# A change to a kernel

A Trainium2 kernel in raw Bass. Each change is traced through the code before it is run; then its result is given, and at the end why.

## The inputs

The reference program's inputs, by name, type and shape:

~~~text
x: float32 [32, 32, 128]
itok_B_0_63: int32 [32]
L0_cond_W: float32 [64, 128, 128]
L0_cond_b: float32 [64, 128]
L0_ffn_router_weight: float32 [8, 128]
L0_ffn_router_bias: float32 [8]
L0_ffn_gate_up_proj: float32 [8, 512, 128]
L0_ffn_gate_up_proj_bias: float32 [8, 512]
L0_ffn_down_proj: float32 [8, 128, 256]
L0_ffn_down_proj_bias: float32 [8, 128]
~~~

## The kernel

This version passes the check below.

~~~python
import concourse.bass as bass
from concourse import mybir
from contextlib import ExitStack
F32 = mybir.dt.float32
F32R = mybir.dt.float32r
BF16 = mybir.dt.bfloat16
I32 = mybir.dt.int32
ALU = mybir.AluOpType
ACT = mybir.ActivationFunctionType
AX_X = mybir.AxisListType.X
P = 128
ALPHA = 1.702
LIMIT = 7.0
TOP_K = 4
WARM_UP = 12
PE_AHEAD = 2
ACT_AHEAD = 1
def adaln_moe_ffn_kernel(
    nc: bass.Bass,
    x_t: bass.AP,
    cat_ids: bass.AP,
    cond_w: bass.AP,
    params: bass.AP,
    gate_up_w: bass.AP,
    down_w: bass.AP,
    out_t: bass.AP,
):
    D, N = x_t.shape
    C = cond_w.shape[0]
    B = cat_ids.shape[1]
    S = N // B
    E = gate_up_w.shape[0]
    I2 = gate_up_w.shape[2]
    KT = I2 // 2 // P
    J = 2 * KT
    HALF = 512
    NH = N // HALF
    BH = HALF // S
    T = N // P
    TH = T // NH
    Q = NH * KT
    QUARTER = HALF // 2
    QUARTERS = N // QUARTER
    BQ = QUARTER // S
    SHARE = [{"sp": 4, "act": 2, "pool": 2}, {"sp": 2, "act": 2, "pool": 4},
             {"sp": 4, "act": 0, "pool": 4}, {"sp": 4, "act": 0, "pool": 4}]
    QUEUES = ("sp", "act", "pool")
    PIECES = [(0, HALF), (HALF, QUARTER), (HALF + QUARTER, QUARTER)]
    GROUPS = 2
    assert D == P and N == NH * HALF and NH == 2 and KT == 2 and E % 2 == 0 and E >= 6 and QUARTERS == len(SHARE)
    def of(e, times, plus=0):
        if isinstance(e, int):
            return times * e + plus
        k, c = e
        return k * (2 * times) + (times * c + plus)
    def after(e, more):
        return e + more if isinstance(e, int) else (e[0], e[1] + more)
    with ExitStack() as ctx:
        def sb(name, shape, dt=F32):
            return ctx.enter_context(nc.sbuf_tensor(name, shape, dt))
        def pb(name, shape):
            return ctx.enter_context(nc.psum_tensor(name, shape, F32))
        def sem(name):
            return ctx.enter_context(nc.semaphore(name))
        y = sb("y", [P, N])
        w_sel = sb("w_sel", [P, B, D])
        cat_bc = sb("cat_bc", [C, B], I32)
        cat_f = sb("cat_f", [C, B])
        onehot = sb("onehot", [C, B])
        prm = sb("prm", [P, params.shape[1]])
        idle = sb("idle", [P, HALF], BF16)
        act_bias = sb("act_bias", [P, E, J])
        bias_now = sb("bias_now", [P, 2, J])
        h = sb("h", [P, N])
        h_hi = sb("h_hi", [P, N], F32R)
        h_lo = sb("h_lo", [P, N], F32R)
        gu_raw = sb("gu_raw", [P, 2, I2])
        gu_hi = [sb(f"gu_hi{i}", [P, I2], F32R) for i in range(2)]
        gu_lo = [sb(f"gu_lo{i}", [P, I2], F32R) for i in range(2)]
        dn = [sb(f"dn{i}", [P, KT * D]) for i in range(2)]
        dn_hi = [sb(f"dn_hi{i}", [P, D], F32R) for i in range(2)]
        dn_lo = [sb(f"dn_lo{i}", [P, D], F32R) for i in range(2)]
        gate = sb("gate", [P, 2, HALF])
        up = sb("up", [P, 2, HALF])
        z = sb("z", [P, 2, Q, HALF])
        z_hi = [sb(f"z_hi{half}", [P, HALF], F32R) for half in range(NH)]
        z_lo = [sb(f"z_lo{half}", [P, HALF], F32R) for half in range(NH)]
        scaled = sb("scaled", [P, NH, HALF])
        lg = sb("lg", [P, NH, TH, E])
        gap = sb("gap", [P, TH, E, E])
        before = sb("before", [P, TH, E, E])
        rank = sb("rank", [P, TH, E])
        top = sb("top", [P, TH])
        shifted = sb("shifted", [P, NH, TH, E])
        minus_one = sb("minus_one", [P, 1])
        table_probe = sb("table_probe", [P, 1])
        silu_s = sb("silu_s", [P, NH, TH, E])
        rest = sb("rest", [P, TH, E])
        inv_rest = sb("inv_rest", [P, TH, E])
        expd = sb("expd", [P, TH, E])
        kept = sb("kept", [P, TH, E])
        denom = sb("denom", [P, TH])
        rdenom = sb("rdenom", [P, TH])
        comb = sb("comb", [P, NH, TH, E])
        comb_t = sb("comb_t", [E, N])
        comb_bc = sb("comb_bc", [P, E, N])
        gate_ps = pb("gate_ps", [P, 2, HALF])
        up_ps = pb("up_ps", [P, 2, HALF])
        down_ps = pb("down_ps", [P, NH, HALF])
        misc_ps = pb("misc_ps", [P, 2, HALF])
        lg_ps = misc_ps[:, 0, 0:TH * E].rearrange("p (t e) -> p t e", e=E)
        cuts = [0]
        for width in (E, E * J, E, E, D, P, E * E, 1):
            cuts.append(cuts[-1] + width)
        router_w, gub, dnb, rb, cond_b, ident, least_gap, row_no = (
            prm[:, a:b] for a, b in zip(cuts, cuts[1:]))
        gub = gub.rearrange("p (e j) -> p e j", j=J)
        cond_b = cond_b[0:C, :]
        least_gap = least_gap.rearrange("p (e j) -> p e j", e=E)
        row_no = row_no[0:C, :]
        x_loaded = [sem(f"x_loaded{i}") for i in range(NH)]
        w_loaded = [sem(f"w_loaded{i}") for i in range(QUARTERS * GROUPS)]
        w_loaded_pool = [sem(f"w_loaded_pool{i}") for i in range(QUARTERS * GROUPS)]
        prm_loaded = sem("prm_loaded")
        cat_loaded = sem("cat_loaded")
        gu_loaded = [sem(f"gu_loaded{i}") for i in range(2)]
        dn_loaded = [sem(f"dn_loaded{i}") for i in range(2)]
        comb_loaded = [[sem(f"comb_loaded{half}_{i}") for i in range(2)] for half in range(NH)]
        out_stored = sem("out_stored")
        idle_ready = sem("idle_ready")
        minus_one_ready = sem("minus_one_ready")
        onehot_ready = sem("onehot_ready")
        biases_ready = sem("biases_ready")
        hps_ready = sem("hps_ready")
        hi_ready = sem("hi_ready")
        lo_ready = sem("lo_ready")
        logits_ready = sem("logits_ready")
        shifted_ready = sem("shifted_ready")
        silu_ready = sem("silu_ready")
        rank_ready = sem("rank_ready")
        comb_ready = sem("comb_ready")
        combt_ready = sem("combt_ready")
        combt_copied = sem("combt_copied")
        bias_placed = sem("bias_placed")
        w_hi_ready = sem("w_hi_ready")
        w_lo_ready = sem("w_lo_ready")
        dn_hi_ready = sem("dn_hi_ready")
        dn_lo_ready = sem("dn_lo_ready")
        z_hi_ready = sem("z_hi_ready")
        z_lo_ready = sem("z_lo_ready")
        gate_ready = sem("gate_ready")
        up_ready = sem("up_ready")
        gate_done = sem("gate_done")
        up_done = sem("up_done")
        up_clamped = sem("up_clamped")
        z_done = sem("z_done")
        down_step = sem("down_step")
        down_read = [sem(f"down_read{half}") for half in range(NH)]
        y_added = sem("y_added")
        pool_added = sem("pool_added")
        dve_step = sem("dve_step")
        block = ctx.enter_context(nc.Block())
        def batches(t, queue, g):
            first = t * BQ + sum(SHARE[t][other] for other in QUEUES[:QUEUES.index(queue)])
            count = SHARE[t][queue] // GROUPS
            return range(first + g * count, first + (g + 1) * count)
        def id_registers(engine, queue):
            return [[engine.alloc_register(f"{queue}_id{t}_{i}") for i in range(SHARE[t][queue])]
                    for t in range(QUARTERS)]
        def load_ids(engine, regs, t, queue):
            first, count = batches(t, queue, 0)[0], SHARE[t][queue]
            for i in range(0, count, 4):
                engine.load(regs[t][i:i + 4], cat_ids[0:1, first + i:first + min(i + 4, count)])
        def gather(engine, regs, t, queue, loaded):
            for g in range(GROUPS):
                for b in batches(t, queue, g):
                    c = engine.snap(regs[t][b - batches(t, queue, 0)[0]], min_val=0, max_val=C - 1)
                    engine.dma_start(w_sel[:, b:b + 1, :],
                                     cond_w[bass.ds(c, 1), :, :].rearrange("c d k -> d c k")
                                     ).then_inc(loaded[t * GROUPS + g], 16)
        def load_down(engine, e, slot):
            engine.dma_start(dn[slot][:, :], down_w[bass.ds(of(e, 1), 1), :, :].rearrange("e p n -> p (e n)")
                             ).then_inc(dn_loaded[slot], 16)
        def add(engine, half, first=0, count=HALF):
            cols = slice(half * HALF + first, half * HALF + first + count)
            return engine.tensor_tensor(y[:, cols], y[:, cols], scaled[:, half, first:first + count], ALU.add)
        def store(engine, piece):
            first, count = PIECES[piece]
            if piece == 0:
                engine.wait_ge(pool_added, 3)
            else:
                engine.wait_ge(y_added, NH * (E - 2) + piece)
            engine.dma_start(out_t[:, first:first + count], y[:, first:first + count]).then_inc(out_stored, 16)
        @block.sync
        def _(sp):
            regs = id_registers(sp, "sp")
            def load_gate_up(e, slot):
                sp.dma_start(gu_raw[:, slot, :],
                             gate_up_w[bass.ds(of(e, 1), 1), :, :].rearrange("e d j -> d (e j)")
                             ).then_inc(gu_loaded[slot], 16)
            def load_comb(e, half):
                sl = slice(half * HALF, (half + 1) * HALF)
                sp.dma_start(comb_bc[:, e, sl], comb_t[e:e + 1, sl].unsqueeze(1).to_broadcast([1, P, HALF])
                             ).then_inc(comb_loaded[half][e % 2], 16)
            sp.dma_start(prm[:, :], params).then_inc(prm_loaded, 16)
            load_ids(sp, regs, 0, "sp")
            load_ids(sp, regs, 1, "sp")
            gather(sp, regs, 0, "sp", w_loaded)
            load_gate_up(0, 0)
            gather(sp, regs, 1, "sp", w_loaded)
            load_ids(sp, regs, 2, "sp")
            load_ids(sp, regs, 3, "sp")
            gather(sp, regs, 2, "sp", w_loaded)
            gather(sp, regs, 3, "sp", w_loaded)
            load_gate_up(1, 1)
            load_down(sp, 0, 0)
            load_down(sp, 1, 1)
            def reload_gate_up(e):
                sp.wait_ge(w_lo_ready, e - 1)
                load_gate_up(e, e % 2)
            reload_gate_up(2)
            reload_gate_up(3)
            for half in range(NH):
                sp.wait_ge(combt_copied, half + 1)
                load_comb(0, half)
                load_comb(1, half)
            reload_gate_up(4)
            for e in range(2, E):
                for half in range(NH):
                    sp.wait_ge(comb_loaded[half][e % 2], 16 * (e // 2))
                    load_comb(e, half)
            for e in range(5, E):
                reload_gate_up(e)
            store(sp, 0)
            store(sp, 2)
            sp.wait_ge(out_stored, 16 * len(PIECES))
        def split_hi(act, e, slot):
            act.wait_ge(gu_loaded[slot], of(e, 8, 16 - 8 * slot))
            nc.scalar.copy(gu_hi[slot][:, :], gu_raw[:, slot, :]).then_inc(w_hi_ready, 1)
            nc.scalar.copy(bias_now[:, slot, :], act_bias[:, bass.ds(of(e, 1), 1), :].rearrange("p e j -> p (e j)")
                           ).then_inc(bias_placed, 1)
        @block.scalar
        def _(act):
            regs = id_registers(act, "act")
            act.dma_start(y[:, 0:HALF], x_t[:, 0:HALF]).then_inc(x_loaded[0], 16)
            load_ids(act, regs, 0, "act")
            gather(act, regs, 0, "act", w_loaded)
            load_ids(act, regs, 1, "act")
            gather(act, regs, 1, "act", w_loaded)
            act.wait_ge(minus_one_ready, 1)
            nc.scalar.activation(table_probe[:, :], minus_one[:, :], ACT.Silu)
            act.dma_start(y[:, HALF:N], x_t[:, HALF:N]).then_inc(x_loaded[1], 16)
            def copy_h(t):
                sl = slice(t * QUARTER, (t + 1) * QUARTER)
                act.wait_ge(hps_ready, t + 1)
                nc.scalar.copy(h_hi[:, sl], down_ps[:, t % 2, 0:QUARTER]).then_inc(hi_ready, 1)
                nc.scalar.copy(h[:, sl], down_ps[:, t % 2, 0:QUARTER]).then_inc(down_read[t % 2], 1)
            def down_upper(e, slot):
                act.wait_ge(dn_loaded[slot], of(e, 8, 16 - 8 * slot))
                nc.scalar.copy(dn_hi[slot][:, :], dn[slot][:, (KT - 1) * D:KT * D]).then_inc(dn_hi_ready, 1)
            def z_upper(e, slot, half):
                q = half * KT + KT - 1
                act.wait_ge(z_done, of(e, Q, q + 1))
                if e != 0:
                    act.wait_ge(down_step, of(e, Q, q + 1 - Q))
                nc.scalar.copy(z_hi[half][:, :], z[:, slot, q, :]).then_inc(z_hi_ready, 1)
            def router_silu(half):
                act.wait_ge(shifted_ready, half + 1)
                nc.scalar.activation(silu_s[:, half], shifted[:, half], ACT.Silu, bias=minus_one[:, 0:1]
                                     ).then_inc(silu_ready, 1)
            def copy_comb(half):
                act.wait_ge(combt_ready, half + 1)
                nc.scalar.copy(comb_t[:, half * HALF:(half + 1) * HALF], misc_ps[0:E, 1 - half, :]
                               ).then_inc(combt_copied, 1)
            def gate_of(e, slot, q):
                if q == 0:
                    act.wait_ge(bias_placed, of(e, 1, 1))
                act.wait_ge(gate_ready, of(e, Q, q + 1))
                if e != 0 or q >= 2:
                    act.wait_ge(z_done, of(e, Q, q - 1))
                nc.scalar.activation(gate[:, q % 2, :], gate_ps[:, q % 2, :], ACT.Silu,
                                     bias=bias_now[:, slot, q % KT:q % KT + 1], scale=ALPHA).then_inc(gate_done, 1)
            def up_of(e, slot, q):
                act.wait_ge(up_ready, of(e, Q, q + 1))
                nc.scalar.activation(up[:, q % 2, :], up_ps[:, q % 2, :], ACT.Identity,
                                     bias=bias_now[:, slot, KT + q % KT:KT + q % KT + 1], scale=1.0 / ALPHA).then_inc(up_done, 1)
            def pair(e, slot, q):
                gate_of(e, slot, q)
                up_of(e, slot, q)
            act.wait_ge(biases_ready, 2)
            split_hi(act, 0, 0)
            copy_h(0)
            copy_h(1)
            pair(0, 0, 0)
            pair(0, 0, 1)
            router_silu(0)
            split_hi(act, 1, 1)
            copy_h(2)
            copy_h(3)
            copy_comb(0)
            pair(0, 0, 2)
            router_silu(1)
            pair(0, 0, 3)
            down_upper(0, 0)
            def pairs(e, slot, qs):
                for q in qs:
                    pair(e, slot, q)
                    if q == 1:
                        split_hi(act, after(e, 1), 1 - slot)
                        z_upper(after(e, -1), 1 - slot, 1)
                    if q == 3:
                        z_upper(e, slot, 0)
                    if q == 0:
                        act.wait_ge(down_step, of(e, Q, -Q))
                        load_down(act, e, slot)
                    if q == 2:
                        down_upper(e, slot)
            copy_comb(1)
            for q in range(ACT_AHEAD):
                pair(1, 1, q)
            with act.Fori(0, E // 2 - 1) as k:
                for slot in (1, 0):
                    e = (k, 2 - slot)
                    pairs(e, slot, range(ACT_AHEAD, Q))
                    pairs(after(e, 1), 1 - slot, range(ACT_AHEAD))
            for q in range(ACT_AHEAD, Q):
                pair(E - 1, 1, q)
            store(act, 1)
        @block.vector
        def _(dve):
            steps = [0]
            def link(ins):
                steps[0] += 1
                ins.then_inc(dve_step, 1)
                dve.wait_ge(dve_step, steps[0])
            def bc(ap):
                return ap.unsqueeze(2).to_broadcast([P, TH, E])
            nc.vector.memset(idle[:, :], 0.0).then_inc(idle_ready, 1)
            nc.vector.memset(minus_one[:, :], -1.0).then_inc(minus_one_ready, 1)
            dve.wait_ge(cat_loaded, 16)
            link(nc.vector.tensor_copy(cat_f[:, :], cat_bc[:, :]))
            dve.wait_ge(prm_loaded, 16)
            nc.vector.tensor_scalar(onehot[:, :], cat_f[:, :], row_no, None, ALU.is_equal).then_inc(onehot_ready, 1)
            nc.vector.tensor_scalar(act_bias[:, :, 0:KT], gub[:, :, 0:KT], ALPHA, None, ALU.mult).then_inc(biases_ready, 1)
            nc.vector.tensor_scalar(act_bias[:, :, KT:J], gub[:, :, KT:J], 1.0, 1.0 / ALPHA, ALU.add, ALU.mult).then_inc(biases_ready, 1)
            def split_lo(e, slot):
                dve.wait_ge(w_hi_ready, of(e, 1, 1))
                nc.vector.tensor_tensor(gu_lo[slot][:, :], gu_raw[:, slot, :], gu_hi[slot][:, :].bitcast(F32),
                                        ALU.subtract).then_inc(w_lo_ready, 1)
            def h_rest(t):
                sl = slice(t * QUARTER, (t + 1) * QUARTER)
                dve.wait_ge(hi_ready, t + 1)
                dve.wait_ge(down_read[t % 2], t // 2 + 1)
                nc.vector.tensor_tensor(h_lo[:, sl], h[:, sl], h_hi[:, sl].bitcast(F32),
                                        ALU.subtract).then_inc(lo_ready, 1)
            def router(half):
                own_lg, s = lg[:, half], shifted[:, half]
                dve.wait_ge(logits_ready, half + 1)
                link(nc.vector.tensor_tensor(own_lg, lg_ps, rb.unsqueeze(1).to_broadcast([P, TH, E]), ALU.add))
                link(nc.vector.tensor_reduce(top[:, :], own_lg, AX_X, ALU.max))
                nc.vector.tensor_tensor(s, own_lg, bc(top[:, :]), ALU.subtract).then_inc(shifted_ready, 1)
                link(nc.vector.tensor_tensor(gap[:, :, :, :], own_lg.unsqueeze(2).to_broadcast([P, TH, E, E]),
                                             own_lg.unsqueeze(3).to_broadcast([P, TH, E, E]), ALU.subtract))
                link(nc.vector.tensor_tensor(before[:, :, :, :], gap[:, :, :, :],
                                             least_gap.unsqueeze(1).to_broadcast([P, TH, E, E]), ALU.is_ge))
                nc.vector.tensor_reduce(rank[:, :, :], before[:, :, :, :], AX_X, ALU.add).then_inc(rank_ready, 1)
                dve.wait_ge(silu_ready, half + 1)
                link(nc.vector.scalar_tensor_tensor(rest[:, :, :], s, -1.0, silu_s[:, half], ALU.add, ALU.subtract))
                link(nc.vector.reciprocal(inv_rest[:, :, :], rest[:, :, :]))
                link(nc.vector.tensor_tensor(expd[:, :, :], silu_s[:, half], inv_rest[:, :, :], ALU.mult))
                dve.wait_ge(rank_ready, half + 1)
                link(nc.vector.scalar_tensor_tensor(kept[:, :, :], rank[:, :, :], float(TOP_K), expd[:, :, :],
                                                    ALU.is_lt, ALU.mult))
                link(nc.vector.tensor_reduce(denom[:, :], kept[:, :, :], AX_X, ALU.add))
                link(nc.vector.reciprocal(rdenom[:, :], denom[:, :]))
                nc.vector.tensor_tensor(comb[:, half], kept[:, :, :], bc(rdenom[:, :]), ALU.mult
                                        ).then_inc(comb_ready, 1)
            def clamp(e, q):
                dve.wait_ge(up_done, of(e, Q, q + 1))
                nc.vector.tensor_scalar(up[:, q % 2, :], up[:, q % 2, :], (1.0 - LIMIT) / ALPHA,
                                        (1.0 + LIMIT) / ALPHA, ALU.max, ALU.min).then_inc(up_clamped, 1)
            def activate(e, slot, q):
                dve.wait_ge(gate_done, of(e, Q, q + 1))
                dve.wait_ge(up_clamped, of(e, Q, q + 1))
                nc.vector.scalar_tensor_tensor(z[:, slot, q, :], gate[:, q % 2, :], SILU_AT_LIMIT,
                                               up[:, q % 2, :], ALU.min, ALU.mult).then_inc(z_done, 1)
            def pair(e, slot, q):
                clamp(e, q)
                activate(e, slot, q)
            def z_lower(e, slot, half):
                dve.wait_ge(z_hi_ready, of(e, NH, half))
                nc.vector.tensor_tensor(z_lo[half][:, :], z[:, slot, half * KT + KT - 1, :],
                                        z_hi[half][:, :].bitcast(F32), ALU.subtract).then_inc(z_lo_ready, 1)
            def weight(e, half, first=0, count=HALF):
                cols = slice(half * HALF + first, half * HALF + first + count)
                return nc.vector.scalar_tensor_tensor(
                    scaled[:, half, first:first + count], down_ps[:, half, first:first + count],
                    dnb[:, bass.ds(of(e, 1), 1)],
                    comb_bc[:, bass.ds(of(e, 1), 1), cols].rearrange("p e n -> p (e n)"),
                    ALU.add, ALU.mult)
            def weight_half(e, slot, half):
                dve.wait_ge(comb_loaded[half][slot], of(e, 8, 16 - 8 * slot))
                dve.wait_ge(down_step, of(e, Q, KT * (half + 1)))
                weight(e, half).then_inc(down_read[half], 1)
            def add_half(e, half):
                dve.wait_ge(down_read[half], of(e, 1, 3))
                add(nc.vector, half).then_inc(y_added, 1)
            split_lo(0, 0)
            h_rest(0)
            h_rest(1)
            pair(0, 0, 0)
            router(0)
            h_rest(2)
            h_rest(3)
            pair(0, 0, 1)
            split_lo(1, 1)
            router(1)
            pair(0, 0, 2)
            pair(0, 0, 3)
            def step(e, slot, last=False):
                before, its_slot = after(e, -1), 1 - slot
                clamp(e, 0)
                activate(e, slot, 0)
                clamp(e, 1)
                if not last:
                    z_lower(before, its_slot, 1)
                activate(e, slot, 1)
                weight_half(before, its_slot, 0)
                clamp(e, 2)
                if not last:
                    add_half(before, 0)
                activate(e, slot, 2)
                clamp(e, 3)
                if not last:
                    z_lower(e, slot, 0)
                weight_half(before, its_slot, 1)
                activate(e, slot, 3)
                if not last:
                    add_half(before, 1)
            with dve.Fori(0, E // 2 - 1) as k:
                step((k, 1), 1)
                step((k, 2), 0)
            step(E - 1, 1, last=True)
            dve.wait_ge(pool_added, 1)
            weight_half(E - 1, 1, 0)
            dve.wait_ge(comb_loaded[1][1], 16 * (E // 2))
            dve.wait_ge(down_step, E * Q)
            dve.wait_ge(pool_added, 2)
            for piece in range(2):
                weight(E - 1, 1, piece * QUARTER, QUARTER).then_inc(down_read[1], 1)
            for piece in range(2):
                dve.wait_ge(down_read[1], E + 2 + piece)
                add(nc.vector, 1, piece * QUARTER, QUARTER).then_inc(y_added, 1)
        @block.gpsimd
        def _(pool):
            regs = id_registers(pool, "pool")
            pool.dma_start(cat_bc[:, :], cat_ids.partition_broadcast(C)).then_inc(cat_loaded, 16)
            for t in range(QUARTERS):
                load_ids(pool, regs, t, "pool")
                gather(pool, regs, t, "pool", w_loaded_pool)
            def down_lower(e, slot):
                pool.wait_ge(dn_hi_ready, of(e, 1, 1))
                nc.gpsimd.tensor_tensor(dn_lo[slot][:, :], dn[slot][:, (KT - 1) * D:KT * D],
                                        dn_hi[slot][:, :].bitcast(F32), ALU.subtract).then_inc(dn_lo_ready, 1)
            def split_lo(e, slot):
                pool.wait_ge(w_hi_ready, of(e, 1, 1))
                nc.gpsimd.tensor_tensor(gu_lo[slot][:, :], gu_raw[:, slot, :], gu_hi[slot][:, :].bitcast(F32),
                                        ALU.subtract).then_inc(w_lo_ready, 1)
            down_lower(0, 0)
            with pool.Fori(0, E // 2 - 1) as k:
                for slot in (1, 0):
                    e = (k, 2 - slot)
                    split_lo(after(e, 1), 1 - slot)
                    down_lower(e, slot)
            pool.wait_ge(y_added, NH * (E - 2))
            for e, half in ((E - 2, 0), (E - 2, 1), (E - 1, 0)):
                pool.wait_ge(down_read[half], e + 3)
                if e == E - 1:
                    pool.wait_ge(pool_added, 2)
                add(nc.gpsimd, half).then_inc(pool_added, 1)
        @block.tensor
        def _(pe):
            def stay_warm(count):
                for _ in range(count):
                    nc.tensor.matmul(misc_ps[:, 1, :], idle[:, 0:P], idle[:, :], start=True, stop=True)
            def condition_bias(t):
                if t >= 2:
                    pe.wait_ge(down_read[t % 2], t // 2)
                hots = onehot[:, t * BQ:(t + 1) * BQ].unsqueeze(2).to_broadcast([C, BQ, S])
                nc.tensor.matmul(down_ps[:, t % 2, 0:QUARTER], cond_b, hots, start=True, stop=False)
                pe.wait_ge(x_loaded[t // 2], 16)
            def condition(t, g):
                pool_count = SHARE[t]["pool"] // GROUPS
                pe.wait_ge(w_loaded[t * GROUPS + g], 16 * (BQ // GROUPS - pool_count))
                pe.wait_ge(w_loaded_pool[t * GROUPS + g], 16 * pool_count)
                for queue in QUEUES:
                    for b in batches(t, queue, g):
                        at = (b - t * BQ) * S
                        last = nc.tensor.matmul(down_ps[:, t % 2, at:at + S], w_sel[:, b, :],
                                                y[:, b * S:(b + 1) * S], start=False, stop=(b == (t + 1) * BQ - 1))
                if g == GROUPS - 1:
                    last.then_inc(hps_ready, 1)
            def logits(t):
                half = t // 2
                if t == 2:
                    pe.wait_ge(shifted_ready, 1)
                pe.wait_ge(down_read[t % 2], half + 1)
                for i in range(QUARTER // P):
                    at = t * QUARTER + i * P
                    last = nc.tensor.matmul(lg_ps[:, (at - half * HALF) // P, :], h[:, at:at + P], router_w,
                                            start=True, stop=True)
                if t % 2 == 1:
                    last.then_inc(logits_ready, 1)
            def transpose_comb(half):
                pe.wait_ge(comb_ready, half + 1)
                for t in range(TH):
                    last = nc.tensor.transpose(misc_ps[0:E, 1 - half, t * P:(t + 1) * P], comb[:, half, t, :], ident)
                last.then_inc(combt_ready, 1)
            def product(ps, slot, tile, first, count, wait_lo=None):
                js = slice(tile * P, (tile + 1) * P)
                ns = slice(first, first + count)
                nc.tensor.matmul(ps, gu_lo[slot][:, js], h_hi[:, ns], start=True, stop=False)
                nc.tensor.matmul(ps, gu_hi[slot][:, js], h_hi[:, ns], start=False, stop=False)
                if wait_lo is not None:
                    pe.wait_ge(lo_ready, wait_lo)
                return nc.tensor.matmul(ps, gu_hi[slot][:, js], h_lo[:, ns], start=False, stop=True)
            def quarter_pair(t, q):
                pe.wait_ge(hi_ready, t + 1)
                cols = slice(t * QUARTER, (t + 1) * QUARTER)
                gate = product(gate_ps[:, q, cols], 0, q, t * QUARTER, QUARTER, t + 1)
                up = product(up_ps[:, q, cols], 0, KT + q, t * QUARTER, QUARTER)
                if t == 1:
                    gate.then_inc(gate_ready, 1)
                    up.then_inc(up_ready, 1)
            def gate_of(e, slot, q, wait_lo=None):
                pe.wait_ge(gate_done, of(e, Q, q - 1))
                product(gate_ps[:, q % 2, :], slot, q % KT, q // KT * HALF, HALF, wait_lo).then_inc(gate_ready, 1)
            def up_of(e, slot, q):
                pe.wait_ge(up_done, of(e, Q, q - 1))
                product(up_ps[:, q % 2, :], slot, KT + q % KT, q // KT * HALF, HALF).then_inc(up_ready, 1)
            def down(e, slot, q, split=True):
                half, tile = q // KT, q % KT
                if tile == 0:
                    pe.wait_ge(down_read[half], of(e, 1, 2))
                ps = down_ps[:, half, :]
                if split and tile == KT - 1:
                    pe.wait_ge(dn_lo_ready, of(e, 1, 1))
                    pe.wait_ge(z_lo_ready, of(e, NH, half))
                    nc.tensor.matmul(ps, dn_lo[slot][:, :], z_hi[half][:, :], start=False, stop=False)
                    nc.tensor.matmul(ps, dn_hi[slot][:, :], z_hi[half][:, :], start=False, stop=False)
                    last = nc.tensor.matmul(ps, dn_hi[slot][:, :], z_lo[half][:, :], start=False, stop=True)
                else:
                    pe.wait_ge(z_done, of(e, Q, q + 1))
                    last = nc.tensor.matmul(ps, dn[slot][:, tile * D:(tile + 1) * D], z[:, slot, q, :],
                                            start=(tile == 0), stop=(tile == KT - 1))
                last.then_inc(down_step, 1)
            def weights_ready(e):
                pe.wait_ge(w_lo_ready, of(e, 1, 1))
            pe.wait_ge(idle_ready, 1)
            stay_warm(WARM_UP)
            pe.wait_ge(prm_loaded, 16)
            pe.wait_ge(onehot_ready, 1)
            condition_bias(0)
            stay_warm(2)
            condition(0, 0)
            stay_warm(3)
            condition(0, 1)
            condition_bias(1)
            stay_warm(3)
            condition(1, 0)
            weights_ready(0)
            quarter_pair(0, 0)
            condition(1, 1)
            quarter_pair(0, 1)
            logits(0)
            quarter_pair(1, 0)
            quarter_pair(1, 1)
            logits(1)
            condition_bias(2)
            condition(2, 0)
            stay_warm(1)
            condition(2, 1)
            condition_bias(3)
            condition(3, 0)
            stay_warm(1)
            condition(3, 1)
            logits(2)
            transpose_comb(0)
            logits(3)
            pe.wait_ge(hi_ready, QUARTERS)
            for q in range(2, Q):
                gate_of(0, 0, q, QUARTERS)
                up_of(0, 0, q)
            def products(e, slot, q, split=True):
                if q == 0:
                    weights_ready(e)
                gate_of(e, slot, q)
                up_of(e, slot, q)
                if q == 0:
                    pe.wait_ge(dn_loaded[1 - slot], of(after(e, -1), 8, 16 - 8 * (1 - slot)))
                down(after(e, -1), 1 - slot, q, split)
            products(1, 1, 0)
            transpose_comb(1)
            products(1, 1, 1, split=False)
            with pe.Fori(0, E // 2 - 1) as k:
                for slot in (1, 0):
                    e = (k, 2 - slot)
                    for q in range(PE_AHEAD, Q):
                        products(e, slot, q)
                    for q in range(PE_AHEAD):
                        products(after(e, 1), 1 - slot, q)
            for q in range(PE_AHEAD, Q):
                products(E - 1, 1, q, split=False)
            pe.wait_ge(dn_loaded[1], 8 * (E - 2) + 16)
            for q in range(Q):
                down(E - 1, 1, q, split=False)
def _silu_at_limit():
    import math
    a = ALPHA * LIMIT
    return a / (1.0 + math.exp(-a))
SILU_AT_LIMIT = _silu_at_limit()
def kernel(x, itok_B_0_63, L0_cond_W, L0_cond_b, L0_ffn_router_weight, L0_ffn_router_bias,
           L0_ffn_gate_up_proj, L0_ffn_gate_up_proj_bias, L0_ffn_down_proj, L0_ffn_down_proj_bias):
    import numpy as np
    import concourse.bacc as bacc
    from concourse import mybir as mb
    from concourse.bass_utils import run_bass_kernel_spmd
    x = np.asarray(x)
    bsz, s, d = x.shape
    n = bsz * s
    gu = np.asarray(L0_ffn_gate_up_proj)
    dnw = np.asarray(L0_ffn_down_proj)
    e, i2, _ = gu.shape
    kt = i2 // 2 // P
    gub = np.asarray(L0_ffn_gate_up_proj_bias).reshape(e, 2 * kt, P).transpose(2, 0, 1).reshape(P, e * 2 * kt)
    cond_b = np.zeros((P, d), np.float32)
    cond_b[:L0_cond_b.shape[0]] = np.asarray(L0_cond_b)
    least_gap = np.where(np.tril(np.ones((e, e), bool), -1), 0.0, np.finfo(np.float32).tiny).astype(np.float32)
    arrays = {
        "x_t": x.reshape(n, d).T,
        "cat_ids": np.asarray(itok_B_0_63).reshape(1, bsz),
        "cond_w": np.asarray(L0_cond_W),
        "params": np.concatenate([
            np.asarray(L0_ffn_router_weight).T, gub, np.asarray(L0_ffn_down_proj_bias).T,
            np.broadcast_to(np.asarray(L0_ffn_router_bias).reshape(1, e), (P, e)), cond_b,
            np.eye(P, dtype=np.float32), np.broadcast_to(least_gap.reshape(1, e * e), (P, e * e)),
            np.arange(P, dtype=np.float32).reshape(P, 1)], axis=1),
        "gate_up_w": gu.transpose(0, 2, 1),
        "down_w": dnw.reshape(e, d, kt, P).transpose(0, 3, 2, 1).reshape(e, P, kt * d),
    }
    arrays = {k: np.ascontiguousarray(v) for k, v in arrays.items()}
    nc = bacc.Bacc("TRN2", target_bir_lowering=False, num_devices=1)
    args = [nc.dram_tensor(k, a.shape, mb.dt.from_np(a.dtype), kind="ExternalInput").ap() for k, a in arrays.items()]
    args.append(nc.dram_tensor("out_t", (d, n), mb.dt.float32, kind="ExternalOutput").ap())
    adaln_moe_ffn_kernel(nc, *args)
    got = run_bass_kernel_spmd(nc, [arrays], core_ids=[0]).results[0]["out_t"]
    return np.ascontiguousarray(np.asarray(got).T).reshape(bsz, s, d)
~~~

## The check

Each version is built for the chip and then run in the instruction-level simulator with its race detector on. The run must end, and the outputs must be finite and agree with the reference within bounds. A version can fail by a data race, a semaphore race, a deadlock, NaN or inf, wrong values, a read of memory that it has not written, or a refusal by the build. The simulator fills memory that was never written with NaN and refuses most reads of bytes that still belong to an earlier tile.

## Change 1, to the kernel above

~~~diff
--- before.py
+++ after.py
@@ -444,11 +444,10 @@
             dve.wait_ge(pool_added, 1)
             weight_half(E - 1, 1, 0)
             dve.wait_ge(comb_loaded[1][1], 16 * (E // 2))
-            dve.wait_ge(down_step, E * Q)
             dve.wait_ge(pool_added, 2)
             for piece in range(2):
+                dve.wait_ge(down_step, (E - 1) * Q + KT + 1 + piece)
                 weight(E - 1, 1, piece * QUARTER, QUARTER).then_inc(down_read[1], 1)
-            for piece in range(2):
                 dve.wait_ge(down_read[1], E + 2 + piece)
                 add(nc.vector, 1, piece * QUARTER, QUARTER).then_inc(y_added, 1)
         @block.gpsimd
@@ -538,11 +537,11 @@
             def up_of(e, slot, q):
                 pe.wait_ge(up_done, of(e, Q, q - 1))
                 product(up_ps[:, q % 2, :], slot, KT + q % KT, q // KT * HALF, HALF).then_inc(up_ready, 1)
-            def down(e, slot, q, split=True):
+            def down(e, slot, q, split=True, first=0, count=HALF):
                 half, tile = q // KT, q % KT
                 if tile == 0:
                     pe.wait_ge(down_read[half], of(e, 1, 2))
-                ps = down_ps[:, half, :]
+                ps = down_ps[:, half, first:first + count]
                 if split and tile == KT - 1:
                     pe.wait_ge(dn_lo_ready, of(e, 1, 1))
                     pe.wait_ge(z_lo_ready, of(e, NH, half))
@@ -551,9 +550,11 @@
                     last = nc.tensor.matmul(ps, dn_hi[slot][:, :], z_lo[half][:, :], start=False, stop=True)
                 else:
                     pe.wait_ge(z_done, of(e, Q, q + 1))
-                    last = nc.tensor.matmul(ps, dn[slot][:, tile * D:(tile + 1) * D], z[:, slot, q, :],
+                    last = nc.tensor.matmul(ps, dn[slot][:, tile * D:(tile + 1) * D],
+                                            z[:, slot, q, first:first + count],
                                             start=(tile == 0), stop=(tile == KT - 1))
-                last.then_inc(down_step, 1)
+                if count == HALF or tile == KT - 1:
+                    last.then_inc(down_step, 1)
             def weights_ready(e):
                 pe.wait_ge(w_lo_ready, of(e, 1, 1))
             pe.wait_ge(idle_ready, 1)
@@ -574,15 +575,13 @@
             quarter_pair(0, 1)
             logits(0)
             quarter_pair(1, 0)
-            quarter_pair(1, 1)
             logits(1)
             condition_bias(2)
             condition(2, 0)
-            stay_warm(1)
+            quarter_pair(1, 1)
             condition(2, 1)
             condition_bias(3)
             condition(3, 0)
-            stay_warm(1)
             condition(3, 1)
             logits(2)
             transpose_comb(0)
@@ -600,8 +599,10 @@
                     pe.wait_ge(dn_loaded[1 - slot], of(after(e, -1), 8, 16 - 8 * (1 - slot)))
                 down(after(e, -1), 1 - slot, q, split)
             products(1, 1, 0)
+            gate_of(1, 1, 1)
             transpose_comb(1)
-            products(1, 1, 1, split=False)
+            up_of(1, 1, 1)
+            down(0, 0, 1, split=False)
             with pe.Fori(0, E // 2 - 1) as k:
                 for slot in (1, 0):
                     e = (k, 2 - slot)
@@ -612,8 +613,11 @@
             for q in range(PE_AHEAD, Q):
                 products(E - 1, 1, q, split=False)
             pe.wait_ge(dn_loaded[1], 8 * (E - 2) + 16)
-            for q in range(Q):
+            for q in range(KT):
                 down(E - 1, 1, q, split=False)
+            for piece in range(2):
+                for q in range(KT, Q):
+                    down(E - 1, 1, q, False, piece * QUARTER, QUARTER)
 def _silu_at_limit():
     import math
     a = ALPHA * LIMIT
~~~

### Trace

1. Hunks in order.
 - DVE tail: the single wait `down_step, E * Q` becomes a per-piece wait `(E - 1) * Q + KT + 1 + piece`. The weight and add loops merge. Touches `down_ps` bank 1, `scaled[:,1]`, `y`, `down_read[1]`, `y_added`.
 - `down`: new `first`/`count` slice `down_ps[:, half]` and `z`. The increment comes only for a full half or for `tile == KT - 1`.
 - PE prologue: `quarter_pair(1, 1)` moves between `condition(2, 0)` and `condition(2, 1)`. Two `stay_warm(1)` go.
 - `products(1, 1, 1, split=False)` is unrolled, with `transpose_comb(1)` between gate and up.
 - PE tail: half 1 of the last expert is computed as two pieces of 256 columns.

2. Sizes: N=1024, HALF=512, QUARTER=256, Q=4, KT=2, BQ=8 (SHARE rows sum to 8), S=32. `down_ps` is [128, 2, 512] fp32, so each half is 2048 bytes, exactly one PSUM bank.

3. Moved `quarter_pair(1, 1)`: can it deadlock? It waits `hi_ready >= 2` and `lo_ready >= 2`, which come from ACT's `copy_h(1)` and DVE's `h_rest(1)`, both early. PE must now first pass `condition_bias(2)`, which needs `down_read[0] >= 1` (`copy_h(0)`) and `x_loaded[1]` (issued by ACT before its main sequence), and `condition(2, 0)`, which needs gathers from SP and Pool. Those gathers wait on no compute. ACT's `pair(0, 0, 1)` waits `gate_ready >= 2`, now later, and `copy_h(2)` sits behind it. PE needs `copy_h(2)` only at `logits(2)`, after the moved call. No cycle.

4. Is an accumulation group disturbed? At the move, the group of t=2 is open in `down_ps` bank 0. `quarter_pair(1, 1)` writes `gate_ps[:, 1, 256:512]` and `up_ps[:, 1, 256:512]`. Its `start=True` clears only those banks' bits; columns 0:256 there were finished by `quarter_pair(0, 1)`. The open group keeps its bits. ACT reads bank 1 of `gate_ps` only after `gate.then_inc(gate_ready, 1)` at t=1, so nobody reads while PE writes.

5. Removed `stay_warm(1)`: it wrote `misc_ps[:, 1, :]` and carried no wait or increment. `transpose_comb(0)` later overwrites what is read of that bank. Nothing is lost except warmth.

6. Unrolled products. `gate_of(1, 1, 1)` waits `gate_done >= 4+0 = 4`, the gate of q=3 of expert 0. Could ACT be behind the transpose? ACT's order is `pair(0, 0, 3)`, `down_upper(0, 0)`, `copy_comb(1)`, and only `copy_comb(1)` needs `transpose_comb(1)`. `pair(0, 0, 3)` needs `z_done >= 2`, from DVE's `pair(0, 0, 1)`, which precedes `router(1)`. So `gate_done` reaches 4 without the transpose. `up_of(1, 1, 1)` waits `up_done >= 4`, also before `copy_comb(1)`. The transpose waits `comb_ready >= 2`; DVE's `router(1)` depends on `router_silu(1)`, which ACT issues before `pair(0, 0, 3)`. `down(0, 0, 1, split=False)` is what `products` called. The order is harmless.

7. Tail counts. Before the last expert's downs, `down_step` has (E-1)*4. Half 0 adds 2 through `count == HALF`. Piece 0 adds nothing at q=2 and 1 at q=3; piece 1 likewise. Totals are (E-1)*Q+3, then E*Q. The DVE waits are (E-1)*Q+3 and (E-1)*Q+4. Increment and wait agree, and the increment sits on the matmul, so it fires on completion.

8. Tail `down_read[1]`. Two `copy_h` increments plus one per expert through E-2 give E+1. Each piece of `weight` gives E+2, then E+3; the add waits E+2 and E+3 match. `y_added` rises in piece order, as ACT's `store(act, 1)` and SP's `store(sp, 2)` expect. `weight` of piece 1 writes `scaled[:, 1, 256:512]` while the add of piece 0 used 0:256: disjoint. Pool's earlier read of `scaled[:, 1]` is closed by `dve.wait_ge(pool_added, 2)`.

9. PSUM bits over the pieces. Piece 1's `start=True` at q=2 clears bits of all of `down_ps` bank 1, including columns 0:256. Piece 0 has already issued its `stop` matmul and accumulates no more; the data stays. Values would be right as arithmetic. The operand slices are 256 fp32 columns, legal within one bank.

10. Is anything ordering DVE's read of piece 0 against PE's writes of piece 1? PE runs piece 0 (q=2, q=3), then immediately piece 1 (q=2, q=3). The only PE waits there are `pe.wait_ge(down_read[half], of(e, 1, 2))` = E+1 and `z_done`; both were already met for piece 0. On DVE, `down_step >= (E-1)*Q+3` releases `weight(E - 1, 1, 0, QUARTER)`, which reads `down_ps[:, 1, 0:256]`. At that moment PE is writing `down_ps[:, 1, 256:512]`, on the same 128 partitions.

11. The bytes are disjoint, but the bank is the same: 2 KiB, all four quadrants. The Trainium skill, in "PSUM — Partial Sum Buffer", says that a TensorE write and a VectorE read in one bank and quadrant at once collide even on disjoint columns, that the hardware does not arbitrate, and that guards must go by bank. PE's second piece would need `down_read[1] >= E+2` to be ordered, and the printed wait is E+1. Before the change, `dve.wait_ge(down_step, E * Q)` held both reads until every PE write of that bank was done; that line is deleted.

12. Does timing hide it? The increment that releases DVE comes when piece 0 completes, while two 256-column fp32 matmuls are next on PE. If DVE has finished half 0 by then, the overlap is direct. If DVE is late, in `weight_half(E - 1, 1, 0)` or waiting for `pool_added`, piece 1 may be finished first; still no semaphore orders them.

13. Other pairs in the tail: DVE's `weight_half(E - 1, 1, 0)` reads bank 0 of `down_ps` while PE writes bank 1, so those do not meet.

14. Weighing: counts, deadlock, accumulation bits and values hold. The one fault is the unordered read of columns 0:256 against the write of columns 256:512 in bank 1 of `down_ps`. A race detector that tracks PSUM by bank should report it; one that compares bytes only would let the version pass. The forecast is a data race by PSUM bank conflict.

Verdict before the run: it fails with a data race (chance of passing: 27 in 100).

### Result

The version failed with a data race.

~~~text
PsumBankConflict: PSUM bank conflict (core 0): DVE READ(down_ps) and the earlier PE WRITE(down_ps) both use PSUM bank 5, partitions 0-31, and nothing orders them: the earlier instruction is PE instruction #334 and engine DVE is only synchronized with PE instructions through #332.
Prior Instruction I-1286 :  PE Matmult wait:S[z_done]>=32 out=[dt.float32@down_ps_set+768:[[1024, 128], [1, 256]]] in=[dt.float32@z_set+3840:[[4096, 128], [1, 256]], dt.float32@dn1_set+128:[[256, 128], [1, 128]]] start_tensor_calc=False stop_tensor_calc=True tile_size=(128, 128) tile_position=(0, 0)  update:S[down_step]++1
Current Instruction I-755 : DVE TensorScalarPtr wait:S[down_step]>=31 out=[dt.float32@scaled_set+512:[[1024, 128], [1, 256]]] in=[dt.float32@down_ps_set+512:[[1024, 128], [1, 256]], dt.float32@prm_set+47:[[377, 128], [1, 1]], dt.float32@comb_bc_set+7680:[[8192, 128], [1, 256]]] op0=AluOpType.add reverse0=False op1=AluOpType.mult reverse1=False apply_transpose=False is_tensor_scalar_addr=False is_scalar_tensor_tensor=True is_tensor_tensor_scan=False negate_second_output=False  update:S[down_read1]++1
~~~

## Trying a fix

Steps 10 and 11 found it: DVE I-755, released by `down_step` 31, reads piece 0 in bank 5 (`down_ps`, half 1); PE #334, I-1286, writes piece 1 there, unordered beyond #332. Overlap needs another bank: `misc_ps[:, 1, :]` is idle since `copy_comb(0)`; a wait would serialize the pieces.

~~~diff
--- before.py
+++ after.py
@@ -392,8 +392,8 @@
                 nc.vector.tensor_tensor(z_lo[half][:, :], z[:, slot, half * KT + KT - 1, :],
                                         z_hi[half][:, :].bitcast(F32), ALU.subtract).then_inc(z_lo_ready, 1)
-            def weight(e, half, first=0, count=HALF):
+            def weight(e, half, first=0, count=HALF, source=down_ps):
                 cols = slice(half * HALF + first, half * HALF + first + count)
                 return nc.vector.scalar_tensor_tensor(
-                    scaled[:, half, first:first + count], down_ps[:, half, first:first + count],
+                    scaled[:, half, first:first + count], source[:, half, first:first + count],
                     dnb[:, bass.ds(of(e, 1), 1)],
                     comb_bc[:, bass.ds(of(e, 1), 1), cols].rearrange("p e n -> p (e n)"),
@@ -448,5 +448,5 @@
             for piece in range(2):
                 dve.wait_ge(down_step, (E - 1) * Q + KT + 1 + piece)
-                weight(E - 1, 1, piece * QUARTER, QUARTER).then_inc(down_read[1], 1)
+                weight(E - 1, 1, piece * QUARTER, QUARTER, (down_ps, misc_ps)[piece]).then_inc(down_read[1], 1)
                 dve.wait_ge(down_read[1], E + 2 + piece)
                 add(nc.vector, 1, piece * QUARTER, QUARTER).then_inc(y_added, 1)
@@ -538,9 +538,9 @@
                 pe.wait_ge(up_done, of(e, Q, q - 1))
                 product(up_ps[:, q % 2, :], slot, KT + q % KT, q // KT * HALF, HALF).then_inc(up_ready, 1)
-            def down(e, slot, q, split=True, first=0, count=HALF):
+            def down(e, slot, q, split=True, first=0, count=HALF, target=down_ps):
                 half, tile = q // KT, q % KT
                 if tile == 0:
                     pe.wait_ge(down_read[half], of(e, 1, 2))
-                ps = down_ps[:, half, first:first + count]
+                ps = target[:, half, first:first + count]
                 if split and tile == KT - 1:
                     pe.wait_ge(dn_lo_ready, of(e, 1, 1))
@@ -618,5 +618,5 @@
             for piece in range(2):
                 for q in range(KT, Q):
-                    down(E - 1, 1, q, False, piece * QUARTER, QUARTER)
+                    down(E - 1, 1, q, False, piece * QUARTER, QUARTER, (down_ps, misc_ps)[piece])
 def _silu_at_limit():
     import math
~~~

Piece 1 is written to and read from `misc_ps[:, 1, 256:512]`, so DVE's read of piece 0 no longer shares a bank with PE's writes. The new risk is the old reader of that bank, `copy_comb(0)`; later `gate_done` waits on PE already order it. `start=True` opens the group afresh, no count changes, and no PSUM is added. DVE still waits for `down_step` 32 before piece 1. A hidden second fault in the merged tail remains possible but unlikely. Chance of passing: 91 in 100.

The patched version passed the check.

The pass bears out the bank conflict as the fault and shows that no second one was hidden behind it in this check; the patched version was not run on a chip. The patch cures the fault: the two pieces no longer share a bank. It adds no wait and gives up no overlap, only a bank that had no later use. No other place needs the same mending. The early hunks passed with the rest but were not tested alone.

## Why change 1 failed

The deciding rule comes from the Trainium skill's page on PSUM: accesses by TensorE and VectorE must be ordered per bank and quadrant, not per byte. Before the change, `dve.wait_ge(down_step, E * Q)` supplied that order for both reads. On a chip, harm comes when the two accesses overlap in time: the page gives `PSUM_COLLISION`, status 1004 and wrong data in the read.

The trace in hindsight. Steps 10 and 11 decided it, and they hold. Step 10's "At that moment PE is writing" is an assumption about timing, which step 12 loosens; the missing order does not depend on it. The result settles the doubt in step 14: the race detector tracks PSUM by bank, not by bytes alone. The counts of steps 7 and 8 hold as well, and the patched version keeps them unchanged. The early hunks (steps 3 to 6) raised no fault in the patched version, which keeps them.

To carry over. When a PSUM result is split into pieces so that a read of one piece by the vector or scalar engine can start while the tensor engine computes the next, check that the pieces lie in different banks or in different quadrants of one bank. Otherwise a semaphore must order the read and the other piece's writes, one way or the other; disjoint columns do not suffice.
